# A change to a kernel

A Trainium2 kernel in raw Bass for eight cores. Each change is traced through the code before it is run; then its result is given, and at the end why.

## The inputs

From the reference program:

~~~python
kernel_name = 'mk_seq_preln_d1_jaxref_2048_7141a3'
~~~

The reference program's inputs, by name, type and shape, before any split over the cores:

~~~text
L0_attn_x: float32 [1, 16384, 2048]
L0_attn_W: float32 [2048, 2048]
L0_attn_lam_logit: float32 [4]
L0_attn_eta: float32 [4]
L0_attn_gamma: float32 [2048]
L0_attn_beta: float32 [2048]
L0_ffn_SU_ug: float32 [2048]
L0_ffn_SU_dp: float32 [8192]
L0_ffn_Wscale_ug: float32 [16384]
L0_ffn_Wscale_dp: float32 [2048]
L0_ffn_W_up: float32 [8192, 2048]
L0_ffn_W_gate: float32 [8192, 2048]
L0_ffn_W_down: float32 [2048, 8192]
~~~

## The kernel

This version passes the check below. Parts that the changes do not touch are left out, as marked.

~~~python
import numpy as np
import contextlib
import concourse.bass as bass
import concourse.mybir as mybir
from concourse.bass_utils import run_bass_kernel_spmd
F32 = mybir.dt.float32
BF16 = mybir.dt.bfloat16
AF = mybir.ActivationFunctionType
ALU = mybir.AluOpType
NCORE = 8
T = 2048
D = 2048
J = 8192
TC = T // 128
DC = D // 128
JC = J // 128
PREV = (NCORE - 1) * TC
NX = PREV + TC
NB = D // 64
NS = 4 * JC
EPS = 1e-5
SCALE = 64.0
RING = 11
FAR = 5.0e5
WH0 = 32
def tile_order():
    tiles = []
    for j in range(TC):
        tiles.append(("O", j))
        tiles += [("P", 6 * j + p) for p in range(6)]
    return tiles + [("P", p) for p in range(6 * TC, PREV)]
XTILES = tile_order()
OWN_AT = [n for n, (kind, _) in enumerate(XTILES) if kind == "O"]
PREV_AT = [n for n, (kind, _) in enumerate(XTILES) if kind == "P"]
PERIOD = 7
Z_BY = [0, 0, 10, 20, 30, 40, 50, 58]
def slot_order():
    slots, visit_of = [], []
    visits = []
    def block(jcs, groups):
        first = len(visits)
        visits.extend(jcs)
        for g in groups:
            for i, jc in enumerate(jcs):
                slots.append((jc, g))
                visit_of.append(first + i)
    for jc in range(8):
        block([jc], [0])
    block([8, 9, 10, 11], [0, 1])
    block([12, 13, 14, 15], [0, 1, 2])
    block([0, 1], [1, 2, 3])
    for jc in range(2, 8):
        block([jc], [1, 2, 3])
    for jc in range(8, 12):
        block([jc], [2, 3])
        block([jc + 4], [3])
    for jc in range(16, JC):
        block([jc], [0, 1, 2, 3])
    return slots, visit_of, visits
SLOTS, VISIT_OF, VISITS = slot_order()
LAST_SLOT = [max(n for n, v in enumerate(VISIT_OF) if v == w) for w in range(len(VISITS))]
SLOT_OF = {s: n for n, s in enumerate(SLOTS)}
H_AT = {7: 7, 8: 13, 9: 19, 10: 26, 11: 40, 12: 44, 13: 57, 14: 63, 15: 70}
T_AT = {1: 23, 2: 61, 3: 99}
U_AT = {1: 31, 2: 69, 3: 107}
SQ_AT = {5: 6, 6: 12, 7: 19, 8: 31, 9: 34, 10: 38, 11: 56, 12: 70, 13: 73, 14: 77, 15: 94}
XH_AT = {5: 9, 6: 15, 7: 21, 8: 33, 9: 36, 10: 41, 11: 59, 12: 72, 13: 75, 14: 79, 15: 97}
def build_nc():
    nc = bass.Bass("TRN2", target_bir_lowering=False)
    xfull = nc.dram_tensor("xfull", [PREV * 128, D], F32, kind="ExternalInput")
    xown = nc.dram_tensor("xown", [T, D], F32, kind="ExternalInput")
    wzT = nc.dram_tensor("wzT", [D, D], F32, kind="ExternalInput")
    wug = nc.dram_tensor("wug", [2 * JC, 128, DC * 128], F32, kind="ExternalInput")
    wdn = nc.dram_tensor("wdn", [NB, 128, JC * 64], F32, kind="ExternalInput")
    cpain = nc.dram_tensor("cpain", [128, 10 + PREV], F32, kind="ExternalInput")
    cpbin = nc.dram_tensor("cpbin", [128, 385 + DC + 3 * JC], F32, kind="ExternalInput")
    cpcin = nc.dram_tensor("cpcin", [128, 256], BF16, kind="ExternalInput")
    exin = nc.dram_tensor("exin", [68, T], F32, kind="ExternalInput")
    gammain = nc.dram_tensor("gammain", [1, D], F32, kind="ExternalInput")
    betain = nc.dram_tensor("betain", [1, D], F32, kind="ExternalInput")
    wsdpin = nc.dram_tensor("wsdpin", [1, D], F32, kind="ExternalInput")
    yout = nc.dram_tensor("yout", [T, D], F32, kind="ExternalOutput")
    x2_dram = nc.dram_tensor("x2_dram", [T, D], F32, kind="Internal")
    v_dram = nc.dram_tensor("v_dram", [4, 128, JC, 512], BF16, kind="Internal")
    wdh_dram = nc.dram_tensor("wdh_dram", [NB, 128, JC, 64], BF16, kind="Internal")
    top = contextlib.ExitStack()
    def sem(name):
        return top.enter_context(nc.semaphore(name))
    def sb(name, shape, dt=F32):
        return top.enter_context(nc.sbuf_tensor(name, shape, dt))
    def ps(stack, name, shape, dt=F32):
        return stack.enter_context(nc.psum_tensor(name, shape, dt))
# ... lines 93 to 96 left out
    s_o = [sem("s_o0"), sem("s_o1")]
    s_gb = sem("s_gb")
    s_x = [sem(f"s_x{i}") for i in range(3)]
    s_x2st = [sem(f"s_x2st{i}") for i in range(3)]
    s_wc = [sem(f"s_wc{i}") for i in range(4)]
    s_wdn = sem("s_wdn")
    s_wdh = [sem("s_wdh0"), sem("s_wdh1")]
    s_vst = [sem(f"s_vst{i}") for i in range(4)]
# ... lines 105 to 107 left out
    s_x2 = [sem(f"s_x2{i}") for i in range(8)]
# ... lines 109 to 113 left out
    pe_h = sem("pe_h")
    pe_ut = sem("pe_ut")
    pe_uh = sem("pe_uh")
    pe_gate = sem("pe_gate")
    pe_up = sem("pe_up")
# ... lines 119 to 128 left out
    dv_hbn = sem("dv_hbn")
    dv_hmv = sem("dv_hmv")
    dv_hg = sem("dv_hg")
    dv_x2 = sem("dv_x2")
    dv_ut = sem("dv_ut")
    dv_uh = sem("dv_uh")
    dv_bu = sem("dv_bu")
# ... lines 136 to 147 left out
    ac_h = sem("ac_h")
# ... lines 149 to 158 left out
    gp_xb = sem("gp_xb")
# ... lines 160 to 180 left out
    K = 1024
    arena = nc.sbuf_base + 4096
    def at(name, shape, dt, off):
        return nc.alloc_sbuf_tensor_at(name, shape, dt, offset=arena + off)
# ... lines 185 to 207 left out
    uT_s = at("uT_s", [128, DC * T], BF16, 0)
# ... lines 209 to 213 left out
    gam_b = at("gam_b", [128, D], F32, 112 * K)
    bet_b = at("bet_b", [128, D], F32, 120 * K)
    clm = at("clm", [68, D], BF16, 192 * K)
    ubf3 = at("ubf3", [128, DC * 512], BF16, 176 * K)
    win = at("win", [128, JC * 64], F32, 64 * K)
    wbp = at("wbp", [128, JC * 64], BF16, 80 * K)
    wbq = at("wbq", [128, JC * 64], BF16, 88 * K)
    wbf = [at(f"wbf{i}", [128, JC * 64], BF16, (96 + 8 * i) * K) for i in range(2)]
    who = [at(f"who{i}", [128, JC * 64], BF16, (112 + 8 * i) * K) for i in range(2)]
    wcb = [at(f"wcb{i}", [128, 2 * DC * 128], BF16, (128 + 8 * i) * K) for i in range(4)]
    wcb_3 = at("wcb_3", [128, 2 * DC * 128], BF16, 56 * K)
    vch = [at(f"vch{i}", [128, 512], BF16, (160 + i) * K) for i in range(4)]
    vch_0 = [at(f"vch_0{i}", [128, 512], BF16, (32 + i) * K) for i in range(4)]
    vb = [at(f"vb{i}", [128, JC * 512], BF16, (64 - 64 * i) * K) for i in range(2)]
# ... lines 228 to 241 left out
    pg = [bank[2], bank[4]]
    pu = [bank[3], bank[5]]
# ... lines 244 to 246 left out
    def u_bank(g, i):
        return (0, 1, 6, 7)[i % 4] if g == 0 else i % 2
    def u_of(g, c):
        return uT_s[:, (16 * g + c) * 512:(16 * g + c + 1) * 512]
    def xt(j):
        return xt14 if j == 14 else xt3[j % 3]
    def wcb_of(v):
        return wcb_3 if v == 3 else wcb[v % 4]
    def vch_of(n):
        return vch_0[n] if n < 4 else vch[n % 4]
    def hmv(j):
        return mv[:, 2 * j:2 * j + 2]
    def stat(name, j):
        col = 64 + 16 * ("sum", "ssq", "m2", "sqm", "var", "veps", "hrs", "xrs", "nb").index(name) + j
        return mv[:, col:col + 1]
    def wr_mov(i, k):
        return wr[i][:, :].rearrange("p (b c d) -> p b c d", b=8, c=4)[:, :, k, :]
    def wh_product(n, part):
        b, k = (n - 7 - WH0) // 5, (n - 7 - WH0) % 5
        return 8 * b + 2 * k + part if 0 <= b < NB and k < 4 else None
    def ut_done(g, p):
        return (16 * g + 2 * p - 6, 8) if g else (2 * (p // 2 + 1), 2 * ((p + 1) // 2))
    def uh_done(g, c):
        return (16 * g + c - 7, 8) if g else (c // 2 + 1, (c + 1) // 2)
    def pe_program(pe):
        def prev_sums(n):
            i = XTILES[n][1]
            pe.wait_ge(s_p[i % RING], 16 * (i // RING + 1))
            pe.wait_ge(gp_w4, i + 1)
            for c in range(DC):
                pe.matmul(pp[:, 4 * c:4 * c + 4], ring[i % RING][:, c * 128:(c + 1) * 128],
                          w8b[i % 8][:, 0:4], start=(i == 0 and c == 0), stop=False)
            pe.matmul(pp[:, 64:68], ones[:, :], w8b[i % 8][:, 4:8],
                      start=False, stop=(i == PREV - 1)).then_inc(pe_x, 1)
        def own_transposes(j, half):
            pe.wait_ge(ac_xb, j + 1)
            if 2 * j + half:
                pe.wait_ge(ac_xt, 2 * j + half)
            for c in range(8 * half, 8 * half + 8):
                ins = pe.transpose(pt[:, (c % 8) * 128:(c % 8 + 1) * 128],
                                   xb[:, c * 128:(c + 1) * 128], i128b_s)
            ins.then_inc(pe_xt, 1)
        def own_z(j, first, last):
            for i in range(first, last):
                q, c = i // DC, i % DC
                m = 4 * j + q
                if i == 0:
                    pe.wait_ge(ac_xt, 2 * j + 2)
                    pe.wait_ge(s_w, 16 * DC)
                if c == 0 and m >= 2:
                    pe.wait_ge(ac_z, m - 1)
                ins = pe.matmul(pz[m % 2][:, :], xnT[j % 2][:, c * 128:(c + 1) * 128],
                                wz[:, c * D + q * 512:c * D + (q + 1) * 512],
                                start=(c == 0), stop=(c == DC - 1))
                if c == DC - 1:
                    ins.then_inc(pe_z, 1)
        def own_state(j, s):
            pe.wait_ge(ac_z, 4 * j + s + 1)
            pe.matmul(pcl[s][0:68, :], clpad[:, 64 - 4 * j:132 - 4 * j],
                            z[j][:, s * 512:(s + 1) * 512], start=(j == 0), stop=False)
        pe.wait_ge(dv_step, 1)
        for n in range(NX):
            j, d = n // PERIOD, n % PERIOD
            if j < TC and d == 0:
                if j:
                    own_z(j - 1, Z_BY[6], Z_BY[7])
                continue
            prev_sums(n)
            if j == TC and d == 0:
                own_z(j - 1, Z_BY[6], 64)
            if j < TC and d == 1:
                if j == 0:
                    pe.wait_ge(s_const, 16 * 3)
                own_transposes(j, 0)
                if j:
                    own_z(j - 1, Z_BY[7], 64)
                own_transposes(j, 1)
            if j < TC and d >= 2:
                own_z(j, Z_BY[d - 1], Z_BY[d])
            if d == 2 and 1 <= j <= TC:
                if j == 1:
                    pe.wait_ge(dv_set, 1)
                for s in range(4):
                    own_state(j - 1, s)
        pe.wait_ge(dv_pp, 1)
        for s in range(4):
            for c in range(DC):
                ins = pe.matmul(pcl[s][0:68, :], pppad[:, c * 68:(c + 1) * 68],
# ... lines 335 to 337 left out
        def h_part(j, q):
            m = 4 * j + q
            if j == 0:
                pe.wait_ge(dv_clm, q + 1)
            if m >= 2:
                pe.wait_ge(ac_h, m - 1)
            if j == 5 and q < 2:
                uh_evacuated(uh_done(0, DC - 1))
            e = slice(q * 512, (q + 1) * 512)
            pe.matmul(ph[m % 2][:, :], bmat[:, :], z[j][:, e], start=True, stop=False)
            pe.matmul(ph[m % 2][:, :], amat[:, j * 128:(j + 1) * 128], clm[:, e],
                      start=False, stop=True).then_inc(pe_h, 1)
        def u_evacuated(done):
            for want, sm in zip(done, (ac_ut, dv_ut)):
                if want:
                    pe.wait_ge(sm, want)
        def uh_evacuated(done):
            for want, sm in zip(done, (ac_uh, dv_uh)):
                if want:
                    pe.wait_ge(sm, want)
        def u_transposes(g, p):
            pe.wait_ge(ac_xh, 4 * g + 4)
            if g == 0 and p in (2, 3):
                pe.wait_ge(ac_h, 20)
            if g and p < 2:
                uh_evacuated(uh_done(g - 1, DC - 2 + p))
            back = 2 if g else 4
            if p >= back:
                u_evacuated(ut_done(g, p - back))
            for c in (2 * p, 2 * p + 1):
                for t in range(4):
                    q = (c % 2) * 512 + t * 128
                    ins = pe.transpose(put[u_bank(g, p)][:, q:q + 128],
                                       xh[t][:, c * 128:(c + 1) * 128], i128b_s)
            ins.then_inc(pe_ut, 1)
        def u_hadamard(g, c):
            back = 2 if g else 4
            u_evacuated(ut_done(g, max(c // 2, 8 - back + c if c < back else 0)))
            if c >= back:
                uh_evacuated(uh_done(g, c - back))
            pe.matmul(bank[u_bank(g, c)][:, :], h128_s, u_of(g, c),
                      start=True, stop=True).then_inc(pe_uh, 1)
        for j in range(5):
            for q in range(4):
                h_part(j, q)
        for p in range(8):
            u_transposes(0, p)
        for c in range(DC):
            u_hadamard(0, c)
        for j in (5, 6):
            for q in range(4):
                h_part(j, q)
        def wh_matmul(n, part):
            m = wh_product(n, part)
            if m is None:
                return
            b, i = m // 8, m % 8
            pe.wait_ge(dv_wh, b + 1)
            if m >= 2:
                pe.wait_ge(ac_wh, m - 1)
            pe.matmul(pw[part][:, :], h128_s, wbf[b % 2][:, i * 512:(i + 1) * 512],
                      start=True, stop=True).then_inc(pe_wh, 1)
        def beside(n, quarter):
            k = 4 * n + quarter
            for j, first in H_AT.items():
                if first <= k < first + 4:
                    h_part(j, k - first)
            for g in (1, 2, 3):
                if T_AT[g] <= k < T_AT[g] + 8:
                    u_transposes(g, k - T_AT[g])
                if U_AT[g] <= k < U_AT[g] + 8:
                    u_hadamard(g, 2 * (k - U_AT[g]))
                    u_hadamard(g, 2 * (k - U_AT[g]) + 1)
            if quarter % 2:
                wh_matmul(n, quarter // 2)
        def ug_products(out, w, i, g, n, part, done):
            for c in range(DC):
                ins = pe.matmul(out[:, :], w[:, (16 * i + c) * 128:(16 * i + c + 1) * 128],
                                u_of(g, c), start=(c == 0), stop=(c == DC - 1))
                if c == 7:
                    beside(n, 2 * part)
            ins.then_inc(done, 1)
            beside(n, 2 * part + 1)
        for n, (jc, g) in enumerate(SLOTS):
            v = VISIT_OF[n]
            pe.wait_ge(s_wc[v % 4], 32 * (v // 4 + 1))
            pe.wait_ge(dv_bu, 8 * (g + 1))
            if n >= 2:
                pe.wait_ge(ac_sil, n - 1)
            ug_products(pg[n % 2], wcb_of(v), 1, g, n, 0, pe_gate)
            if n >= 2:
                pe.wait_ge(dv_v, n - 1)
            ug_products(pu[n % 2], wcb_of(v), 0, g, n, 1, pe_up)
        pe.wait_ge(ac_wh, 8 * NB)
        for grp in range(16):
            tb, dq = grp // 4, grp % 4
# ... lines 434 to 449 left out
    def dve_program(dv):
        steps = [0]
        def step(ins):
            steps[0] += 1
            ins.then_inc(dv_step, 1)
        def wait_step():
            dv.wait_ge(dv_step, steps[0])
        def weights_of_earlier():
            for k in range(4):
                dv.wait_ge(ac_ew, k + 1)
                e = ew[:, :].rearrange("p (i k) -> p i k", k=4)[:, :, k]
                dv.scalar_tensor_tensor(e, expo_s, FAR, e,
                                        ALU.is_lt, ALU.mult).then_inc(dv_ew, 1)
# ... lines 463 to 488 left out
        def aggregate(n):
            dv.wait_ge(dv_bn, n + 1)
            dv.bn_aggr(mv[:, 2 * n:2 * n + 2], bst[n % 3][:, :]).then_inc(dv_mv, 1)
# ... lines 492 to 521 left out
            dv.tensor_copy(clm[:, s * 512:(s + 1) * 512], pcl[s][0:68, :]).then_inc(dv_clm, 1)
        def u_butterfly(g, first, last):
            own = uT_s[:, g * 8192:(g + 1) * 8192].rearrange("p (c t) -> p c t", t=512)
            other = uT_s[:, (g + 1) * 8192:(g + 2) * 8192] if g < 3 else ubf3[:, :]
            tmp = other.rearrange("p (c t) -> p c t", t=512)
            for k in range(first, last):
                lvl, sub = k // 2, k % 2
                src, dst = (own, tmp) if lvl % 2 == 0 else (tmp, own)
                d = 1 << lvl
                lo, hi = [src.rearrange("p (a two d) t -> p a two d t", two=2, d=d)[:, :, i, :, :]
                          for i in range(2)]
                out = dst.rearrange("p (a two d) t -> p a two d t", two=2, d=d)[:, :, sub, :, :]
                if k == 0:
                    for want, sm in zip(uh_done(g, DC - 1), (ac_uh, dv_uh)):
                        dv.wait_ge(sm, want)
                    if g == 1:
                        for i in range(4):
                            dv.wait_ge(s_vst[i], 16)
                    if g == 2:
                        dv.wait_ge(s_x2st[2], 16 * 4)
                if sub == 0 and (g or k):
                    dv.wait_ge(dv_bu, 8 * g + k)
                (dv.tensor_sub if sub else dv.tensor_add)(out, lo, hi).then_inc(dv_bu, 1)
        def h_sums(j):
            for q in range(4):
                dv.wait_ge(ac_h, 4 * j + q + 1)
                ins = dv.bn_stats(bst[j % 2][:, 6 * q:6 * q + 6],
                                  hs[j % 2][:, q * 512:(q + 1) * 512])
            ins.then_inc(dv_hbn, 1)
            dv.wait_ge(dv_hbn, j + 1)
            dv.bn_aggr(hmv(j), bst[j % 2][:, :]).then_inc(dv_hmv, 1)
        def x2_of(j):
            if j == 0:
                dv.wait_ge(s_gb, 32)
            dv.wait_ge(dv_hmv, j + 1)
            dv.scalar_tensor_tensor(hs[j % 2][:, :], hs[j % 2][:, :], hmv(j)[:, 0:1],
                                    gam_b[:, :], ALU.subtract, ALU.mult).then_inc(dv_hg, 1)
            dv.wait_ge(gp_hrs, j + 1)
            dv.wait_ge(gp_xb, j + 1)
            dv.wait_ge(dv_hg, j + 1)
            dv.scalar_tensor_tensor(xt(j)[:, :], hs[j % 2][:, :], stat("hrs", j), xt(j)[:, :],
                                    ALU.mult, ALU.add, accum_out=stat("sum", j)).then_inc(dv_x2, 1)
        for j in range(5):
            h_sums(j)
            x2_of(j)
        for p in range(1, 8, 2):
            dv.wait_ge(pe_ut, p + 1)
            for c in (2 * p, 2 * p + 1):
                dv.tensor_scalar(u_of(0, c), put[u_bank(0, p)][:, (c % 2) * 512:(c % 2 + 1) * 512],
                                 suT[:, c:c + 1], None, ALU.mult).then_inc(dv_ut, 1)
        for c in range(1, DC, 2):
            dv.wait_ge(pe_uh, c + 1)
            dv.tensor_copy(u_of(0, c), bank[u_bank(0, c)][:, :]).then_inc(dv_uh, 1)
        u_butterfly(0, 0, 8)
        def halves(buf, dist):
            vv = buf[:, :].rearrange("p (g two q) -> p g two q", two=2, q=dist * 64)
            return vv[:, :, 0, :], vv[:, :, 1, :]
# ... lines 579 to 602 left out
        def v_of(n):
            jc, r = SLOTS[n][0], n % 2
            dv.wait_ge(ac_sil, n + 1)
            dv.wait_ge(pe_up, n + 1)
            if n == 4:
                dv.wait_ge(pe_h, 36)
            if n >= 8:
                dv.wait_ge(s_vst[n % 4], 16 * (n // 4))
            dv.scalar_tensor_tensor(vch_of(n)[:, :], pu[r][:, :], vscT[:, jc:jc + 1],
                                    silb[n % 2][:, :], ALU.mult, ALU.mult).then_inc(dv_v, 1)
        h_sums(5)
        x2_of(5)
        v_of(0)
        h_sums(6)
        x2_of(6)
        v_of(1)
        h_sums(7)
        v_of(2)
        x2_of(7)
        v_of(3)
        h_sums(8)
        v_of(4)
        x2_of(8)
        v_of(5)
        h_sums(9)
        x2_of(9)
        v_of(6)
        h_sums(10)
        v_of(7)
        x2_of(10)
        v_of(8)
        u_butterfly(1, 0, 2)
        v_of(9)
        u_butterfly(1, 2, 5)
        v_of(10)
        u_butterfly(1, 5, 8)
        v_of(11)
        h_sums(11)
        v_of(12)
        x2_of(11)
        v_of(13)
        h_sums(12)
        x2_of(12)
        v_of(14)
        h_sums(13)
        v_of(15)
        x2_of(13)
        v_of(16)
        h_sums(14)
        x2_of(14)
        v_of(17)
        v_of(18)
        u_butterfly(2, 0, 3)
        v_of(19)
        u_butterfly(2, 3, 5)
        v_of(20)
        u_butterfly(2, 5, 8)
        v_of(21)
        h_sums(15)
        x2_of(15)
        for n in range(22, 28):
            v_of(n)
        u_butterfly(3, 0, 3)
        v_of(28)
        u_butterfly(3, 3, 5)
        v_of(29)
        u_butterfly(3, 5, 8)
        for n in range(30, NS):
            v_of(n)
            m = n - WH0
# ... lines 673 to 690 left out
    def act_program(ac):
        ac.dma_start(out=cpa_s[:, :], in_=cpain[:, :]).then_inc(s_lam, 16)
        ac.dma_start(out=cpc_s[:, :], in_=cpcin[:, :]).then_inc(s_const, 16)
        ac.dma_start(out=cpb_s[:, :], in_=cpbin[:, :]).then_inc(s_const, 16)
        ac.dma_start(out=ex_s[:, :], in_=exin[:, :]).then_inc(s_const, 16)
# ... lines 696 to 703 left out
        def matrices():
            ac.wait_ge(s_const, 16 * 3)
            for k in range(4):
                ac.activation(dec[k][:, :], td_s, AF.Exp,
                              scale=lnl[:, k:k + 1]).then_inc(ac_ex, 1)
            ac.wait_ge(dv_step, 7)
            for k in range(4):
                ac.activation(dec[k][:, 0:1], rend_s, AF.Exp,
                              scale=lnl[:, k:k + 1]).then_inc(ac_ex, 1)
            ac.activation(extmp[:, :], ex_s[:, :], AF.Exp, scale=lnl[0:68, 4:5]).then_inc(ac_ex, 1)
        def own_centred(j):
            n = OWN_AT[j]
            ac.wait_ge(dv_mv, n + 1)
            if j:
                ac.wait_ge(pe_xt, 2 * j)
            ac.activation(xb[:, :], xo[j % 2][:, :], AF.Identity,
                          bias=mv[:, 2 * n:2 * n + 1], scale=-1.0).then_inc(ac_xb, 1)
        def own_turned(j, half):
            ac.wait_ge(pe_xt, 2 * j + half + 1)
            if half == 0 and j >= 2:
                ac.wait_ge(pe_z, 4 * (j - 1))
            ac.copy(xnT[j % 2][:, half * 1024:(half + 1) * 1024], pt[:, :]).then_inc(ac_xt, 1)
        def own_z(j, q):
            m = 4 * j + q
            if m == 0:
                ac.wait_ge(dv_set, 1)
            ac.wait_ge(pe_z, m + 1)
            ac.wait_ge(gp_rs, j + 1)
            ac.activation(z[j][:, q * 512:(q + 1) * 512], pz[m % 2][:, :], AF.Identity,
                          scale=rso[:, j:j + 1]).then_inc(ac_z, 1)
# ... lines 734 to 744 left out
        def h_out(j, q):
            ac.wait_ge(pe_h, 4 * j + q + 1)
            if j >= 2:
                ac.wait_ge(dv_x2, j - 1)
            ac.copy(hs[j % 2][:, q * 512:(q + 1) * 512],
                    ph[(4 * j + q) % 2][:, :]).then_inc(ac_h, 1)
        def u_turned(g, p):
            ac.wait_ge(pe_ut, 8 * g + p + 1)
            if g:
                ac.wait_ge(dv_bu, 8 * g)
            for c in (2 * p, 2 * p + 1):
                ac.activation(u_of(g, c), put[u_bank(g, p)][:, (c % 2) * 512:(c % 2 + 1) * 512],
                              AF.Identity, scale=suT[:, c:c + 1]).then_inc(ac_ut, 1)
        def u_out(g, c):
            ac.wait_ge(pe_uh, 16 * g + c + 1)
            ac.copy(u_of(g, c), bank[u_bank(g, c)][:, :]).then_inc(ac_uh, 1)
        def square(j):
            ac.wait_ge(dv_x2, j + 1)
            if j >= 4:
                ac.wait_ge(pe_ut, 8 * (j // 4))
            ac.activation(xh[j % 4][:, :], xt(j)[:, :], AF.Square,
                          accum_out=stat("ssq", j)).then_inc(ac_sq, 1)
        def normalize(j):
            ac.wait_ge(gp_nb, j + 1)
            ac.activation(xh[j % 4][:, :], xt(j)[:, :], AF.Identity, bias=stat("nb", j),
                          scale=stat("xrs", j)).then_inc(ac_xh, 1)
        def silu(n):
            ac.wait_ge(pe_gate, n + 1)
            if n >= 2:
                ac.wait_ge(dv_v, n - 1)
            jc = SLOTS[n][0]
            ac.activation(silb[n % 2][:, :], pg[n % 2][:, :], AF.Silu,
                          scale=wsgT[:, jc:jc + 1]).then_inc(ac_sil, 1)
# ... lines 778 to 787 left out
        def h_chunk(j):
            for q in range(4):
                h_out(j, q)
# ... lines 791 to 799 left out
        h_chunk(4)
        normalize(2)
        square(3)
        normalize(3)
        for p in range(0, 8, 2):
            u_turned(0, p)
        for c in range(0, DC, 2):
            u_out(0, c)
        square(4)
        h_chunk(5)
        normalize(4)
        h_chunk(6)
        def beside(n, quarter):
            k = 4 * n + quarter
            for j, first in H_AT.items():
                if first <= k < first + 4:
                    h_out(j, k - first)
            for g in (1, 2, 3):
                if T_AT[g] <= k < T_AT[g] + 8:
                    u_turned(g, k - T_AT[g])
                if U_AT[g] <= k < U_AT[g] + 8:
                    u_out(g, 2 * (k - U_AT[g]))
                    u_out(g, 2 * (k - U_AT[g]) + 1)
            if quarter % 2:
                wh_out(n, quarter // 2)
            for j, at_k in SQ_AT.items():
                if at_k == k:
                    square(j)
            for j, at_k in XH_AT.items():
                if at_k == k:
                    normalize(j)
# ... lines 831 to 835 left out
        def load_x2(n):
            tb, dq, t = n // 16, n // 4 % 4, n % 4
            r = (tb * 4 + t) * 128
            if n >= 8:
                ac.wait_ge(s_y[n % 8], 16 * (n // 8))
            ac.dma_start(out=xe[n % 8][:, :],
                         in_=x2_dram[r:r + 128, dq * 512:(dq + 1) * 512]).then_inc(s_x2[n % 8], 16)
# ... lines 843 to 857 left out
    def sp_program(sy):
        for j in range(TC):
            if j >= 2:
                sy.wait_ge(ac_xb, j - 1)
            sy.dma_start(out=xo[j % 2][:, :],
                         in_=xown[j * 128:(j + 1) * 128, :]).then_inc(s_o[j % 2], 16)
        def load_x(j):
            sy.dma_start(out=xt(j)[:, :],
                         in_=xown[j * 128:(j + 1) * 128, :]).then_inc(s_x[j % 3], 16)
        def store_x2(j):
            sy.wait_ge(dv_x2, j + 1)
            sy.dma_start(out=x2_dram[j * 128:(j + 1) * 128, :],
                         in_=xt(j)[:, :]).then_inc(s_x2st[j % 3], 16)
        def reload_x(j):
            sy.wait_ge(s_x2st[j % 3], 16 * (j // 3))
            sy.wait_ge(ac_xh, j - 2)
            load_x(j)
        def store_v(n):
            jc, g = SLOTS[n]
            sy.wait_ge(dv_v, n + 1)
            sy.dma_start(out=v_dram[g, :, jc, :], in_=vch_of(n)[:, :]).then_inc(s_vst[n % 4], 16)
        def stored_v(n):
            for i in range(4):
                sy.wait_ge(s_vst[i], 16 * ((n - i) // 4 + 1))
        def load_v(tb, p):
            sy.dma_start(out=vb[tb % 2][:, p * 4096:(p + 1) * 4096],
                         in_=v_dram[tb, :, p * 8:(p + 1) * 8, :].rearrange("q c t -> q (c t)")
                         ).then_inc(s_vp[p], 16)
        def load_wr(n):
            dq, quad = n // 16 % 4, n % 16
            sy.dma_start(out=wr[n % 8][:, :].rearrange("q (b k) -> q b k", b=8),
                         in_=wdh_dram[dq * 8:(dq + 1) * 8, :, quad * 4:(quad + 1) * 4, :]
                         .rearrange("b q c d -> q b (c d)")).then_inc(s_wr[n % 8], 16)
# ... lines 891 to 895 left out
        sy.dma_start(out=gam_b[:, :], in_=gammain[0:1, :].broadcast_to([128, D])).then_inc(s_gb, 16)
        sy.dma_start(out=bet_b[:, :], in_=betain[0:1, :].broadcast_to([128, D])).then_inc(s_gb, 16)
        sy.wait_ge(pe_x, PREV)
        load_x(1)
        sy.wait_ge(pe_cl, 4)
        load_x(2)
        for j in range(6):
            store_x2(j)
            reload_x(j + 3)
        store_v(0)
        store_x2(6)
        store_v(1)
        reload_x(9)
        store_v(2)
        store_x2(7)
        store_v(3)
        reload_x(10)
        store_v(4)
        store_x2(8)
        store_v(5)
        reload_x(11)
        store_x2(9)
        store_v(6)
        reload_x(12)
        store_v(7)
        store_x2(10)
        store_v(8)
        reload_x(13)
        sy.wait_ge(pe_h, 48)
        load_x(14)
        for n in range(9, 14):
            store_v(n)
        store_x2(11)
        store_v(14)
        store_x2(12)
        store_v(15)
        store_x2(13)
        store_v(16)
        reload_x(15)
        store_x2(14)
        for n in range(17, 22):
            store_v(n)
        store_x2(15)
        for n in range(22, NS):
            store_v(n)
            if n == 27:
                sy.wait_ge(s_x2st[0], 16 * 6)
                sy.wait_ge(s_x2st[1], 16 * 5)
                sy.wait_ge(ac_xh, TC)
                sy.dma_start(out=win[:, :], in_=wdn[0, :, :]).then_inc(s_wdn, 16)
            m = n - WH0
# ... lines 947 to 961 left out
        sy.dma_start(out=wsd_b[:, :], in_=wsdpin[0:1, :].broadcast_to([128, D])).then_inc(s_wsd, 16)
# ... lines 963 to 970 left out
    def pool_program(gp):
        steps = [0]
        def step(ins):
            steps[0] += 1
            ins.then_inc(gp_step, 1)
        def wait_step():
            gp.wait_ge(gp_step, steps[0])
        def load_prev(i):
            if i >= RING:
                gp.wait_ge(pe_x, i - RING + 1)
            gp.dma_start(out=ring[i % RING][:, :],
                         in_=xfull[i * 128:(i + 1) * 128, :]).then_inc(s_p[i % RING], 16)
# ... lines 983 to 1022 left out
        def add_beta(j):
            gp.wait_ge(s_x[j % 3], 16 * (j // 3 + 1))
            gp.tensor_tensor(xt(j)[:, :], xt(j)[:, :], bet_b[:, :], ALU.add).then_inc(gp_xb, 1)
        def h_deviation(j):
            gp.wait_ge(dv_hmv, j + 1)
            step(gp.tensor_scalar(stat("veps", j), hmv(j)[:, 1:2], EPS, 1.0, ALU.add, ALU.mult))
            wait_step()
            gp.tensor_tensor(stat("hrs", j), stat("veps", j), nhalf[:, 0:1],
                             ALU.pow).then_inc(gp_hrs, 1)
        def x2_deviation(j):
            gp.wait_ge(ac_sq, j + 1)
            step(gp.tensor_scalar(stat("m2", j), stat("sum", j), 1.0 / D, 1.0, ALU.mult, ALU.mult))
            step(gp.tensor_scalar(stat("var", j), stat("ssq", j), 1.0 / D, EPS, ALU.mult, ALU.add))
            wait_step()
            step(gp.tensor_tensor(stat("sqm", j), stat("m2", j), stat("m2", j), ALU.mult))
            wait_step()
            step(gp.tensor_tensor(stat("var", j), stat("var", j), stat("sqm", j), ALU.subtract))
            wait_step()
            step(gp.tensor_tensor(stat("xrs", j), stat("var", j), nhalf[:, 0:1], ALU.pow))
            wait_step()
            gp.tensor_scalar(stat("nb", j), stat("m2", j), stat("xrs", j), -1.0, ALU.mult,
                             ALU.mult).then_inc(gp_nb, 1)
        def load_w(v):
            if v == 0 or v == 1:
                gp.wait_ge(pe_h, 8 * v + 8)
            elif v == 2:
                gp.wait_ge(pe_h, 24)
            elif v == 3:
                gp.wait_ge(pe_cl, 4)
            else:
                gp.wait_ge(pe_up, LAST_SLOT[v - 4] + 1)
            if v == 7:
                gp.wait_ge(pe_h, 32)
            for i in range(2):
                gp.dma_start(out=wcb_of(v)[:, i * 2048:(i + 1) * 2048],
                             in_=wug[2 * VISITS[v] + i, :, :]).then_inc(s_wc[v % 4], 16)
        gp.wait_ge(s_gb, 32)
        add_beta(0)
        for j in range(4):
            h_deviation(j)
            add_beta(j + 1)
            x2_deviation(j)
        load_w(0)
        load_w(1)
        load_w(3)
        h_deviation(4)
        add_beta(5)
        x2_deviation(4)
        load_w(2)
        h_deviation(5)
        add_beta(6)
        load_w(4)
        x2_deviation(5)
        h_deviation(6)
        add_beta(7)
        load_w(5)
        x2_deviation(6)
        h_deviation(7)
        add_beta(8)
        load_w(6)
        x2_deviation(7)
        h_deviation(8)
        add_beta(9)
        load_w(7)
        load_w(8)
        h_deviation(9)
        load_w(9)
        add_beta(10)
        h_deviation(10)
        load_w(10)
        x2_deviation(8)
        load_w(11)
        x2_deviation(9)
        x2_deviation(10)
        add_beta(11)
        h_deviation(11)
        load_w(12)
        add_beta(12)
        load_w(13)
        x2_deviation(11)
        h_deviation(12)
        add_beta(13)
        load_w(14)
        h_deviation(13)
        add_beta(14)
        load_w(15)
        h_deviation(14)
        x2_deviation(12)
        x2_deviation(13)
        x2_deviation(14)
        add_beta(15)
        h_deviation(15)
        x2_deviation(15)
        for n in range(NS):
            v = VISIT_OF[n] + 4
            if n == LAST_SLOT[VISIT_OF[n]] and 16 <= v < len(VISITS):
                load_w(v)
            m = n - 11 - WH0
            if m >= 0 and m % 5 == 0 and m // 5 < NB:
# ... lines 1122 to 1137 left out
def _hadamard(n):
    h = np.array([[1.0]], dtype=np.float64)
    while h.shape[0] < n:
        h = np.block([[h, h], [h, -h]])
    return h
_NC_CACHE = [None]
def kernel(**inputs):
    import ml_dtypes
    x = np.asarray(inputs["L0_attn_x"])
    W = np.asarray(inputs["L0_attn_W"])
# ... lines 1148 to 1161 left out
    def by_j(w):
        return w.reshape(JC, 128, DC, 128).transpose(0, 3, 2, 1).reshape(JC, 128, DC * 128)
    def columns(v):
        return np.ascontiguousarray(v.reshape(-1, 128).T).astype(np.float32)
    wug = np.ascontiguousarray(np.stack([by_j(W_up), by_j(W_gate)], axis=1)
                               ).reshape(2 * JC, 128, DC * 128)
# ... lines 1168 to 1210 left out
~~~

## The check

Each version is built for the chip and then run in the instruction-level simulator with its race detector on. The run must end, and the outputs must be finite and agree with the reference within bounds. A version can fail by a data race, a semaphore race, a deadlock, NaN or inf, wrong values, a read of memory that it has not written, or a refusal by the build. The simulator fills memory that was never written with NaN and refuses most reads of bytes that still belong to an earlier tile. The race detector takes semaphore waits and drains, with what follows from them, as order. Queue order serves between TensorE's matmuls and transposes, except in the row-tile case below; on another engine it does not order a compute instruction's write after an earlier compute instruction's read, whatever the distance. It also counts as data races, when nothing orders them, two engines on one PSUM bank and 32-partition quadrant, reads included; two matmuls from different row tiles of one tiling mode into one bank and quadrant; and two Pool instructions in which different Q7 cores both read or both write the same 16 partitions, the cores being counted from each operand's start partition. A wait on an engine's compute instruction covers its earlier compute instructions. Most reads of SBUF or PSUM bytes last written under another tensor's name are refused, padding included.

## Change 1, to the kernel above

~~~diff
--- before.py
+++ after.py
@@ -24,16 +24,18 @@
 FAR = 5.0e5
 WH0 = 32
 def tile_order():
-    tiles = []
+    tiles, p = [], 0
     for j in range(TC):
         tiles.append(("O", j))
-        tiles += [("P", 6 * j + p) for p in range(6)]
-    return tiles + [("P", p) for p in range(6 * TC, PREV)]
+        for _ in range(6 if j < 4 else 7):
+            tiles.append(("P", p))
+            p += 1
+    return tiles + [("P", i) for i in range(p, PREV)]
 XTILES = tile_order()
 OWN_AT = [n for n, (kind, _) in enumerate(XTILES) if kind == "O"]
 PREV_AT = [n for n, (kind, _) in enumerate(XTILES) if kind == "P"]
-PERIOD = 7
-Z_BY = [0, 0, 10, 20, 30, 40, 50, 58]
+def z_by(j):
+    return [0, 0, 10, 20, 30, 40, 50, 58] if j < 4 else [0, 0, 9, 18, 27, 36, 45, 52, 58]
 def slot_order():
     slots, visit_of = [], []
     visits = []
@@ -46,25 +48,30 @@
                 visit_of.append(first + i)
     for jc in range(8):
         block([jc], [0])
-    block([8, 9, 10, 11], [0, 1])
-    block([12, 13, 14, 15], [0, 1, 2])
+    block([8, 9, 10, 11, 12], [0, 1])
+    block([13, 14, 15, 16], [0, 1, 2])
     block([0, 1], [1, 2, 3])
     for jc in range(2, 8):
         block([jc], [1, 2, 3])
-    for jc in range(8, 12):
+    for jc in range(8, 13):
         block([jc], [2, 3])
-        block([jc + 4], [3])
-    for jc in range(16, JC):
+        if jc < 12:
+            block([jc + 5], [3])
+    for jc in range(17, JC):
         block([jc], [0, 1, 2, 3])
     return slots, visit_of, visits
 SLOTS, VISIT_OF, VISITS = slot_order()
 LAST_SLOT = [max(n for n, v in enumerate(VISIT_OF) if v == w) for w in range(len(VISITS))]
+W_BUF = [(0, 1, 2, 4, 0, 1, 2, 3, 0, 1, 2, 3, 4)[v] if v < 13 else (v - 13) % 4
+         for v in range(len(VISITS))]
+W_USE = [W_BUF[:v].count(b) + 1 for v, b in enumerate(W_BUF)]
+W_LAST = [max([u for u in range(v) if W_BUF[u] == b], default=None) for v, b in enumerate(W_BUF)]
 SLOT_OF = {s: n for n, s in enumerate(SLOTS)}
-H_AT = {7: 7, 8: 13, 9: 19, 10: 26, 11: 40, 12: 44, 13: 57, 14: 63, 15: 70}
-T_AT = {1: 23, 2: 61, 3: 99}
-U_AT = {1: 31, 2: 69, 3: 107}
-SQ_AT = {5: 6, 6: 12, 7: 19, 8: 31, 9: 34, 10: 38, 11: 56, 12: 70, 13: 73, 14: 77, 15: 94}
-XH_AT = {5: 9, 6: 15, 7: 21, 8: 33, 9: 36, 10: 41, 11: 59, 12: 72, 13: 75, 14: 79, 15: 97}
+H_AT = {6: 3, 7: 10, 8: 16, 9: 22, 10: 29, 11: 36, 12: 42, 13: 59, 14: 65, 15: 73}
+T_AT = {1: 26, 2: 63, 3: 92}
+U_AT = {1: 34, 2: 71, 3: 100}
+SQ_AT = {4: 3, 5: 10, 6: 16, 7: 22, 8: 42, 9: 44, 10: 47, 11: 59, 12: 72, 13: 75, 14: 79, 15: 88}
+XH_AT = {4: 5, 5: 12, 6: 18, 7: 25, 8: 43, 9: 46, 10: 49, 11: 62, 12: 74, 13: 77, 14: 81, 15: 90}
 def build_nc():
     nc = bass.Bass("TRN2", target_bir_lowering=False)
     xfull = nc.dram_tensor("xfull", [PREV * 128, D], F32, kind="ExternalInput")
@@ -98,7 +105,7 @@
     s_gb = sem("s_gb")
     s_x = [sem(f"s_x{i}") for i in range(3)]
     s_x2st = [sem(f"s_x2st{i}") for i in range(3)]
-    s_wc = [sem(f"s_wc{i}") for i in range(4)]
+    s_wc = [sem(f"s_wc{i}") for i in range(5)]
     s_wdn = sem("s_wdn")
     s_wdh = [sem("s_wdh0"), sem("s_wdh1")]
     s_vst = [sem(f"s_vst{i}") for i in range(4)]
@@ -129,6 +136,7 @@
     dv_hbn = sem("dv_hbn")
     dv_hmv = sem("dv_hmv")
     dv_hg = sem("dv_hg")
+    dv_xb = sem("dv_xb")
     dv_x2 = sem("dv_x2")
     dv_ut = sem("dv_ut")
     dv_uh = sem("dv_uh")
@@ -221,7 +229,7 @@
     wbf = [at(f"wbf{i}", [128, JC * 64], BF16, (96 + 8 * i) * K) for i in range(2)]
     who = [at(f"who{i}", [128, JC * 64], BF16, (112 + 8 * i) * K) for i in range(2)]
     wcb = [at(f"wcb{i}", [128, 2 * DC * 128], BF16, (128 + 8 * i) * K) for i in range(4)]
-    wcb_3 = at("wcb_3", [128, 2 * DC * 128], BF16, 56 * K)
+    wcb.append(at("wcb4", [128, 2 * DC * 128], BF16, 56 * K))
     vch = [at(f"vch{i}", [128, 512], BF16, (160 + i) * K) for i in range(4)]
     vch_0 = [at(f"vch_0{i}", [128, 512], BF16, (32 + i) * K) for i in range(4)]
     vb = [at(f"vb{i}", [128, JC * 512], BF16, (64 - 64 * i) * K) for i in range(2)]
@@ -250,8 +258,6 @@
         return uT_s[:, (16 * g + c) * 512:(16 * g + c + 1) * 512]
     def xt(j):
         return xt14 if j == 14 else xt3[j % 3]
-    def wcb_of(v):
-        return wcb_3 if v == 3 else wcb[v % 4]
     def vch_of(n):
         return vch_0[n] if n < 4 else vch[n % 4]
     def hmv(j):
@@ -305,29 +311,34 @@
             pe.matmul(pcl[s][0:68, :], clpad[:, 64 - 4 * j:132 - 4 * j],
                             z[j][:, s * 512:(s + 1) * 512], start=(j == 0), stop=False)
         pe.wait_ge(dv_step, 1)
+        j = 0
         for n in range(NX):
-            j, d = n // PERIOD, n % PERIOD
-            if j < TC and d == 0:
+            if n in OWN_AT:
+                j = OWN_AT.index(n)
                 if j:
-                    own_z(j - 1, Z_BY[6], Z_BY[7])
+                    own_z(j - 1, z_by(j - 1)[-2], z_by(j - 1)[-1])
                 continue
+            d = n - OWN_AT[j]
             prev_sums(n)
-            if j == TC and d == 0:
-                own_z(j - 1, Z_BY[6], 64)
-            if j < TC and d == 1:
+            if d == 1:
                 if j == 0:
                     pe.wait_ge(s_const, 16 * 3)
                 own_transposes(j, 0)
                 if j:
-                    own_z(j - 1, Z_BY[7], 64)
+                    own_z(j - 1, z_by(j - 1)[-1], 64)
                 own_transposes(j, 1)
-            if j < TC and d >= 2:
-                own_z(j, Z_BY[d - 1], Z_BY[d])
-            if d == 2 and 1 <= j <= TC:
+            elif d < len(z_by(j)) - 1:
+                own_z(j, z_by(j)[d - 1], z_by(j)[d])
+            elif d == len(z_by(j)) - 1:
+                own_z(j, z_by(j)[d - 1], 64)
+            if d == 2 and j:
                 if j == 1:
                     pe.wait_ge(dv_set, 1)
                 for s in range(4):
                     own_state(j - 1, s)
+            if d == len(z_by(j)):
+                for s in range(4):
+                    own_state(j, s)
         pe.wait_ge(dv_pp, 1)
         for s in range(4):
             for c in range(DC):
@@ -341,7 +352,7 @@
                 pe.wait_ge(dv_clm, q + 1)
             if m >= 2:
                 pe.wait_ge(ac_h, m - 1)
-            if j == 5 and q < 2:
+            if j == 6 and q < 2:
                 uh_evacuated(uh_done(0, DC - 1))
             e = slice(q * 512, (q + 1) * 512)
             pe.matmul(ph[m % 2][:, :], bmat[:, :], z[j][:, e], start=True, stop=False)
@@ -358,7 +369,7 @@
         def u_transposes(g, p):
             pe.wait_ge(ac_xh, 4 * g + 4)
             if g == 0 and p in (2, 3):
-                pe.wait_ge(ac_h, 20)
+                pe.wait_ge(ac_h, 24)
             if g and p < 2:
                 uh_evacuated(uh_done(g - 1, DC - 2 + p))
             back = 2 if g else 4
@@ -377,16 +388,13 @@
                 uh_evacuated(uh_done(g, c - back))
             pe.matmul(bank[u_bank(g, c)][:, :], h128_s, u_of(g, c),
                       start=True, stop=True).then_inc(pe_uh, 1)
-        for j in range(5):
+        for j in range(6):
             for q in range(4):
                 h_part(j, q)
         for p in range(8):
             u_transposes(0, p)
         for c in range(DC):
             u_hadamard(0, c)
-        for j in (5, 6):
-            for q in range(4):
-                h_part(j, q)
         def wh_matmul(n, part):
             m = wh_product(n, part)
             if m is None:
@@ -420,14 +428,14 @@
             beside(n, 2 * part + 1)
         for n, (jc, g) in enumerate(SLOTS):
             v = VISIT_OF[n]
-            pe.wait_ge(s_wc[v % 4], 32 * (v // 4 + 1))
+            pe.wait_ge(s_wc[W_BUF[v]], 32 * W_USE[v])
             pe.wait_ge(dv_bu, 8 * (g + 1))
             if n >= 2:
                 pe.wait_ge(ac_sil, n - 1)
-            ug_products(pg[n % 2], wcb_of(v), 1, g, n, 0, pe_gate)
+            ug_products(pg[n % 2], wcb[W_BUF[v]], 1, g, n, 0, pe_gate)
             if n >= 2:
                 pe.wait_ge(dv_v, n - 1)
-            ug_products(pu[n % 2], wcb_of(v), 0, g, n, 1, pe_up)
+            ug_products(pu[n % 2], wcb[W_BUF[v]], 0, g, n, 1, pe_up)
         pe.wait_ge(ac_wh, 8 * NB)
         for grp in range(16):
             tb, dq = grp // 4, grp % 4
@@ -550,20 +558,31 @@
             ins.then_inc(dv_hbn, 1)
             dv.wait_ge(dv_hbn, j + 1)
             dv.bn_aggr(hmv(j), bst[j % 2][:, :]).then_inc(dv_hmv, 1)
-        def x2_of(j):
+        def h_scaled(j):
             if j == 0:
                 dv.wait_ge(s_gb, 32)
             dv.wait_ge(dv_hmv, j + 1)
             dv.scalar_tensor_tensor(hs[j % 2][:, :], hs[j % 2][:, :], hmv(j)[:, 0:1],
                                     gam_b[:, :], ALU.subtract, ALU.mult).then_inc(dv_hg, 1)
+        def x2_of(j):
+            if j < 2:
+                dv.wait_ge(gp_xb, j + 1)
+            else:
+                dv.wait_ge(s_x[j % 3], 16 * (j // 3 + 1))
+                dv.tensor_add(xt(j)[:, :], xt(j)[:, :], bet_b[:, :]).then_inc(dv_xb, 1)
+                dv.wait_ge(dv_xb, j - 1)
             dv.wait_ge(gp_hrs, j + 1)
-            dv.wait_ge(gp_xb, j + 1)
             dv.wait_ge(dv_hg, j + 1)
             dv.scalar_tensor_tensor(xt(j)[:, :], hs[j % 2][:, :], stat("hrs", j), xt(j)[:, :],
                                     ALU.mult, ALU.add, accum_out=stat("sum", j)).then_inc(dv_x2, 1)
-        for j in range(5):
+        def finish(j):
+            h_scaled(j)
+            x2_of(j)
+        for j in range(4):
             h_sums(j)
-            x2_of(j)
+            finish(j)
+        h_sums(4)
+        h_scaled(4)
         for p in range(1, 8, 2):
             dv.wait_ge(pe_ut, p + 1)
             for c in (2 * p, 2 * p + 1):
@@ -610,63 +629,68 @@
                 dv.wait_ge(s_vst[n % 4], 16 * (n // 4))
             dv.scalar_tensor_tensor(vch_of(n)[:, :], pu[r][:, :], vscT[:, jc:jc + 1],
                                     silb[n % 2][:, :], ALU.mult, ALU.mult).then_inc(dv_v, 1)
+        x2_of(4)
         h_sums(5)
-        x2_of(5)
         v_of(0)
+        finish(5)
+        v_of(1)
         h_sums(6)
-        x2_of(6)
-        v_of(1)
+        finish(6)
+        v_of(2)
         h_sums(7)
-        v_of(2)
-        x2_of(7)
         v_of(3)
+        finish(7)
+        v_of(4)
         h_sums(8)
-        v_of(4)
-        x2_of(8)
+        finish(8)
         v_of(5)
         h_sums(9)
-        x2_of(9)
         v_of(6)
+        finish(9)
+        v_of(7)
         h_sums(10)
-        v_of(7)
-        x2_of(10)
         v_of(8)
+        finish(10)
+        v_of(9)
         u_butterfly(1, 0, 2)
-        v_of(9)
+        v_of(10)
         u_butterfly(1, 2, 5)
-        v_of(10)
+        v_of(11)
         u_butterfly(1, 5, 8)
-        v_of(11)
+        v_of(12)
         h_sums(11)
-        v_of(12)
-        x2_of(11)
         v_of(13)
+        finish(11)
+        v_of(14)
         h_sums(12)
-        x2_of(12)
-        v_of(14)
+        finish(12)
+        v_of(15)
         h_sums(13)
-        v_of(15)
-        x2_of(13)
         v_of(16)
+        finish(13)
+        v_of(17)
         h_sums(14)
-        x2_of(14)
-        v_of(17)
         v_of(18)
-        u_butterfly(2, 0, 3)
+        finish(14)
         v_of(19)
-        u_butterfly(2, 3, 5)
+        h_sums(15)
         v_of(20)
+        finish(15)
+        v_of(21)
+        u_butterfly(2, 0, 2)
+        v_of(22)
+        u_butterfly(2, 2, 5)
+        v_of(23)
         u_butterfly(2, 5, 8)
-        v_of(21)
-        h_sums(15)
-        x2_of(15)
-        for n in range(22, 28):
-            v_of(n)
-        u_butterfly(3, 0, 3)
+        v_of(24)
+        v_of(25)
+        v_of(26)
+        u_butterfly(3, 0, 2)
+        v_of(27)
+        u_butterfly(3, 2, 5)
         v_of(28)
-        u_butterfly(3, 3, 5)
+        u_butterfly(3, 5, 8)
         v_of(29)
-        u_butterfly(3, 5, 8)
         for n in range(30, NS):
             v_of(n)
             m = n - WH0
@@ -800,15 +824,12 @@
         h_chunk(4)
         normalize(2)
         square(3)
+        h_chunk(5)
         normalize(3)
         for p in range(0, 8, 2):
             u_turned(0, p)
         for c in range(0, DC, 2):
             u_out(0, c)
-        square(4)
-        h_chunk(5)
-        normalize(4)
-        h_chunk(6)
         def beside(n, quarter):
             k = 4 * n + quarter
             for j, first in H_AT.items():
@@ -899,43 +920,53 @@
         load_x(1)
         sy.wait_ge(pe_cl, 4)
         load_x(2)
-        for j in range(6):
+        for j in range(4):
             store_x2(j)
             reload_x(j + 3)
+        store_x2(4)
         store_v(0)
+        reload_x(7)
+        store_x2(5)
+        store_v(1)
+        reload_x(8)
         store_x2(6)
-        store_v(1)
+        store_v(2)
+        store_v(3)
         reload_x(9)
-        store_v(2)
         store_x2(7)
-        store_v(3)
+        store_v(4)
         reload_x(10)
-        store_v(4)
         store_x2(8)
         store_v(5)
-        reload_x(11)
+        store_v(6)
         store_x2(9)
-        store_v(6)
-        reload_x(12)
         store_v(7)
+        store_v(8)
         store_x2(10)
-        store_v(8)
-        reload_x(13)
+        store_v(9)
         sy.wait_ge(pe_h, 48)
         load_x(14)
-        for n in range(9, 14):
-            store_v(n)
+        store_v(10)
+        reload_x(11)
+        reload_x(12)
+        store_v(11)
+        reload_x(13)
+        store_v(12)
+        store_v(13)
         store_x2(11)
         store_v(14)
         store_x2(12)
         store_v(15)
+        store_v(16)
         store_x2(13)
-        store_v(16)
+        store_v(17)
         reload_x(15)
+        store_v(18)
         store_x2(14)
-        for n in range(17, 22):
-            store_v(n)
+        store_v(19)
+        store_v(20)
         store_x2(15)
+        store_v(21)
         for n in range(22, NS):
             store_v(n)
             if n == 27:
@@ -1050,72 +1081,68 @@
             elif v == 3:
                 gp.wait_ge(pe_cl, 4)
             else:
-                gp.wait_ge(pe_up, LAST_SLOT[v - 4] + 1)
-            if v == 7:
-                gp.wait_ge(pe_h, 32)
+                if v == 7:
+                    gp.wait_ge(pe_h, 32)
+                else:
+                    gp.wait_ge(pe_up, LAST_SLOT[W_LAST[v]] + 1)
             for i in range(2):
-                gp.dma_start(out=wcb_of(v)[:, i * 2048:(i + 1) * 2048],
-                             in_=wug[2 * VISITS[v] + i, :, :]).then_inc(s_wc[v % 4], 16)
+                gp.dma_start(out=wcb[W_BUF[v]][:, i * 2048:(i + 1) * 2048],
+                             in_=wug[2 * VISITS[v] + i, :, :]).then_inc(s_wc[W_BUF[v]], 16)
         gp.wait_ge(s_gb, 32)
         add_beta(0)
-        for j in range(4):
-            h_deviation(j)
-            add_beta(j + 1)
-            x2_deviation(j)
+        add_beta(1)
+        load_w(3)
+        h_deviation(0)
+        x2_deviation(0)
+        h_deviation(1)
         load_w(0)
+        x2_deviation(1)
+        h_deviation(2)
+        x2_deviation(2)
         load_w(1)
-        load_w(3)
+        h_deviation(3)
+        x2_deviation(3)
         h_deviation(4)
-        add_beta(5)
+        load_w(2)
         x2_deviation(4)
-        load_w(2)
         h_deviation(5)
-        add_beta(6)
         load_w(4)
+        load_w(5)
         x2_deviation(5)
         h_deviation(6)
-        add_beta(7)
-        load_w(5)
+        load_w(6)
         x2_deviation(6)
         h_deviation(7)
-        add_beta(8)
-        load_w(6)
+        load_w(7)
+        load_w(12)
+        load_w(8)
         x2_deviation(7)
         h_deviation(8)
-        add_beta(9)
-        load_w(7)
-        load_w(8)
+        load_w(9)
+        load_w(10)
         h_deviation(9)
-        load_w(9)
-        add_beta(10)
+        load_w(11)
         h_deviation(10)
-        load_w(10)
         x2_deviation(8)
-        load_w(11)
         x2_deviation(9)
         x2_deviation(10)
-        add_beta(11)
         h_deviation(11)
-        load_w(12)
-        add_beta(12)
         load_w(13)
+        load_w(14)
         x2_deviation(11)
         h_deviation(12)
-        add_beta(13)
-        load_w(14)
+        load_w(15)
         h_deviation(13)
-        add_beta(14)
-        load_w(15)
+        load_w(16)
+        x2_deviation(12)
         h_deviation(14)
-        x2_deviation(12)
         x2_deviation(13)
         x2_deviation(14)
-        add_beta(15)
         h_deviation(15)
         x2_deviation(15)
         for n in range(NS):
             v = VISIT_OF[n] + 4
-            if n == LAST_SLOT[VISIT_OF[n]] and 16 <= v < len(VISITS):
+            if n == LAST_SLOT[VISIT_OF[n]] and 17 <= v < len(VISITS):
                 load_w(v)
             m = n - 11 - WH0
             if m >= 0 and m % 5 == 0 and m // 5 < NB:
~~~

### Trace

1. Hunks in order.
 - `tile_order`: 7 P tiles after each O tile from j=4; `z_by(j)` replaces `Z_BY`.
 - `slot_order`: blocks 8..12 and 13..16. New `W_BUF`, `W_USE` and `W_LAST`.
 - `H_AT`, `T_AT`, `U_AT`, `SQ_AT`, `XH_AT`: new positions.
 - `s_wc` gains a fifth semaphore; `dv_xb` is added; `wcb_3` becomes `wcb[4]` at 56K.
 - PE: prologue keyed on `OWN_AT`; `h_part(5)` comes before the u transposes; weights are picked by `W_BUF`.
 - DVE: `x2_of` is split into `h_scaled` and `x2_of`, beta is added on DVE for j>=2, and `v_of`, butterflies and h work are reordered.
 - ACT: `square(4)`, `normalize(4)` and `h_chunk(6)` move into the tables.
 - SP: stores and reloads are reordered; `load_x(14)` now precedes `reload_x(11)`.
 - Pool: load and deviation order changes; `add_beta` is left for j=0,1 only.

2. Prologue counts. O tiles fall at 0, 7, 14, 21, 28, 36, and so on. Own tiles use 4*6+12*7=108 of the 112 P tiles, so 4 remain at the end. For j=3, `z_by` has length 8: d=2..6 give products up to 50, the next O tile gives 50..58, and d=1 gives 58..64. For j>=4 the length is 9: d=2..7 reach 52, then 58 and 64 follow. For j=15, d=8 runs 52..64 and d=9 runs `own_state(15)`. Tiles at d=10 and 11 do only `prev_sums`. Every j gets 64 products and one state update.

3. Slots. Slots 0-7 are jc 0..7 with g0; 8-12 are jc 8..12 g0; 13-17 the same g1; 18-21, 22-25 and 26-29 are jc 13..16 with g0, g1, g2. So `LAST_SLOT[8]`=13, `LAST_SLOT[12]`=17 and slot 23 is (14, 1).

4. Can weight visit 12 collide in `wcb[4]` (56K-64K)? That is the second half of group 3 of `uT_s` (48K-64K). `load_w(12)` waits `pe_up` for slot 3, and its last reader is slot 17. The first later writer is `u_butterfly(2, 0, 2)`, whose tmp is group 3. It follows `v_of(21)`, which has `dv.wait_ge(pe_up, n + 1)` = 22, so slot 17 is finished. Closed. Visit 7 is the first user of `wcb[3]`, so dropping its `pe_up` wait loses no reader; `pe_h` 32 remains.

5. Semaphore counts for weights: v=3 has `W_USE` 1 on buffer 4 and v=12 has 2, giving waits of 32 and 64 on `s_wc[4]`. v=7 waits 32 on `s_wc[3]`. v=13 is buffer 0, with `W_LAST` 8. These agree with two DMAs of 16 each.

6. The beta add: `tensor_add` on `xt(j)` increments `dv_xb`, then `dv_xb` >= j-1 is awaited. j=2 gives 1 and j=15 gives 14, which match. `bet_b` is covered by `s_gb` 32 at j=0.

7. Does `s_x[2]` still name the right load? Loads 2, 5, 8, 11 and 14 share it. SP now issues `load_x(14)`, `store_v(10)`, `reload_x(11)`. After 2, 5 and 8 the count is 48, load 14 makes 64 and load 11 makes 80. `x2_of(11)` waits `16 * (11 // 3 + 1)` = 64, which load 14 can supply alone. `reload_x(11)` waits `s_x2st[2]` and `ac_xh`, neither of which orders its data before the DVE add. `v_of(13)` waits only for store 9 on `s_vst[1]`. The Trainium skill says each in-flight buffer needs its own DMA semaphore, since another DMA's increments can fill the count. So the write of `xt3[2]` by load 11 and the DVE access are unordered by this wait: a real defect. In timing, load 11 goes out about slot 10-11, after `normalize(8)` at k=43, and the DVE reaches the add after slot 13, so the run probably carries on with right data.

8. u group 1: T at 26..33, U at 34..41. `u_butterfly(1, 0, 2)` follows `v_of(9)` and needs `u_out` from k=41, slot 10 quarter 1. PE in slot 10 needs at that point `ac_sil` 9; its later `dv_v` wait is 9. No cycle. Group 2: T at 63..70 needs `dv_bu` 16, completed after `v_of(11)`, well before slot 15. Closed.

9. Group 3: T at 92..99. k=92 is slot 23, quarter 0. p=0 and p=1 run at quarters 0 and 1. At quarter 2, k=94, `u_transposes(3, 2)` has back=2 and calls `u_evacuated(ut_done(3, 0))`, which is (48-6, 8) = `ac_ut` >= 42. ACT counts 8 for g=0 and 16 each for g=1 and 2, that is 40. So 42 is exactly `u_turned(3, 0)`.

10. What does `u_turned(3, 0)` wait for? `ac.wait_ge(dv_bu, 8 * g)` = 24, all of butterfly 2. The new DVE order is `v_of(22)`, `u_butterfly(2, 2, 5)`, `v_of(23)`, `u_butterfly(2, 5, 8)`. So only 21 increments precede `v_of(23)`, and it waits `pe_up` >= 24.

11. When does PE raise `pe_up` to 24? In `ug_products`, part 1 of slot 23, `beside(n, 2 * part)` is called at c==7, and `ins.then_inc(done, 1)` follows the whole c loop. So the blocked transpose sits before the increment. PE waits for ACT (`ac_ut` 42), ACT for DVE (`dv_bu` 24), DVE for PE (`pe_up` 24).

12. Could something break the cycle? The other side of `ut_done` is `dv_ut` 8, already met in group 0. The queues keep issue order, and only `u_turned` increments `ac_ut`. Before the change T was 99, so p=2 came at k=101 (slot 25), while butterfly 2 ended after `v_of(20)`; the new order moved both ways. The cycle stands on every schedule.

13. Remaining: group 3 hadamards end at k=107 in slot 26, and butterfly 3 starts after `v_of(26)`, which would fit if reached. Pool: `load_w(13)` waits `pe_up` 14, available before `normalize(11)` at k=62. Nothing further found. Lines left out of `sp_program` and the wh code do not touch this cycle.

14. Forecast. Two faults: the exchanged count on `s_x[2]` around slot 13, and a closed wait cycle in slot 23. The first comes earlier in the program, and a race report there is possible, but it depends on how the wait is credited with increments of one queue. The second stops PE, ACT and DVE on every schedule, so the run should end in deadlock.

Verdict before the run: it deadlocks (chance of passing: 2 in 100).

### Result

The version failed with a semaphore race.

~~~text
SemaphoreRace: DVE (I-20520) waits for semaphore $119 s_x2 >= 64, which can be met by SP (I-25191) (incremented it to 64) and also by SP (I-25196) (incremented it to 80): on hardware the wait may pass after either.
~~~

## Trying a fix

Step 7 found it: `x2_of(11)` waits for `s_x2` >= 64; I-25191 is `load_x(14)`, raising it to 64, and I-25196 is `reload_x(11)`, raising it to 80. Load 14 must follow `store_x2(11)`. Steps 9 to 12 hold too, so butterfly 2 must end before `v_of(23)`.

~~~diff
--- before.py
+++ after.py
@@ -681,6 +681,6 @@
         v_of(22)
         u_butterfly(2, 2, 5)
+        u_butterfly(2, 5, 8)
         v_of(23)
-        u_butterfly(2, 5, 8)
         v_of(24)
         v_of(25)
@@ -946,5 +946,4 @@
         store_v(9)
         sy.wait_ge(pe_h, 48)
-        load_x(14)
         store_v(10)
         reload_x(11)
@@ -955,4 +954,5 @@
         store_v(13)
         store_x2(11)
+        load_x(14)
         store_v(14)
         store_x2(12)
~~~

Load 11 alone now raises `s_x[2]` to 64, and load 14 starts after `dv_x2` 12, hence after the DVE wait. `finish(14)` comes later, so no cycle arises there. `dv_bu` 24 now needs only slot 22, which frees the transposes in slot 23, provided ACT runs `silu(22)` before `beside(23, 0)`, which is likely but rests on left-out lines. A further hidden race in the reordered work remains possible. Chance of passing: 77 in 100.

The patched version passed the check.

With both edits in place the run met neither a race nor a deadlock; the `v_of(23)` swap was not tested alone, and the version was not run on a chip. The patch cures the race but gives up the early issue of load 14 and the butterfly's interleave with `v_of(23)`. "Load 14 must follow `store_x2(11)`" is too strong: a semaphore of its own for load 14 would also do. "Butterfly 2 must end before `v_of(23)`" is too strong as well: it holds for `T_AT[3]` = 92 while `u_turned(3, 0)` waits for `dv_bu` 24, and the group 3 positions could be moved later instead. The place of `silu(22)` was a guess at left-out lines.

## Why change 1 failed

For a wait for at least a count, an increment that it did not count and by which it can also be met is safe only when ordered after the wait or after the increments that it counted. The message shows this rule, and the Trainium skill's page on DMA gives one semaphore per in-flight slot. Before the change SP issued `reload_x(11)` well ahead of `load_x(14)`, and that version passed. The change issued load 14 first, and load 11's increments are ordered neither after the wait in `x2_of(11)` nor after those of load 14. Issue order alone would not be enough, since the packets of a DMA may be spread over engines that nothing orders; the patch makes load 14 wait for `dv_x2` 12, which comes after the wait. On a chip DVE could add beta to `xt3[2]` before load 11 has landed.

For the second fault, work that an engine must finish to release another may not stand behind a wait on what that other does later.

The trace in hindsight. Step 14 went wrong in the ranking. It says of the `s_x[2]` fault that a race report "depends on how the wait is credited with increments of one queue", and puts the deadlock first. The wait in `x2_of(11)` comes after `v_of(13)`, while the cycle of steps 9 to 12 needs slot 23, so execution meets the race first. Step 7's closing remark that the run "probably carries on with right data" weighed timing where the check weighs order.

The cycle in steps 9 to 12 follows from the printed lines, but no run showed it: the first stopped at the race, and the patched version no longer has the cycle, since butterfly 2 ends before `v_of(23)`.

To carry over. When DMAs that share a counting semaphore are reissued in another order, recompute which DMA brings the count to each wait's value, and treat a wait that a different DMA can satisfy as a failure met at that wait, ahead of any later deadlock.
